# A change to a kernel

A Trainium2 kernel in Tile. Each change is traced through the code before it is run; then its result is given, and at the end why.

## The inputs

From the reference program:

~~~python
kernel_name = 'mk_perceiver_d4_seqx_r4_d57b8e'
~~~

The reference program's inputs, by name, type and shape:

~~~text
x: float32 [1, 128, 256]
ctx_1024: float32 [1, 12544, 256]
fside_SxS2_0: float32 [128, 12544]
fside_BxS2_0: float32 [1, 12544]
mask_BxS2_ik0: int32 [1, 12544]
mask_Bx1x1xS2_fk0: float32 [1, 1, 1, 12544]
L0_xattn_q_w: float32 [256, 256]
L0_xattn_q_b: float32 [256]
L0_xattn_k_w: float32 [256, 256]
L0_xattn_k_b: float32 [256]
L0_xattn_v_w: float32 [256, 256]
L0_xattn_v_b: float32 [256]
L0_attn_Wq: float32 [256, 256]
L0_attn_bq: float32 [256]
L0_attn_Wk: float32 [256, 256]
L0_attn_bk: float32 [256]
L0_attn_Wv: float32 [256, 256]
L0_attn_bv: float32 [256]
L0_ffn_Wg: float32 [256, 16]
L0_ffn_bg: float32 [16]
L0_ffn_w1: float32 [16, 256, 256]
L0_ffn_b1: float32 [16, 1]
L0_ffn_w2: float32 [16, 256, 256]
L0_ffn_b2: float32 [16, 1]
L0_ffn_w3: float32 [16, 256, 256]
L0_ffn_b3: float32 [16, 1]
L1_xattn_Wk: float32 [256, 256]
L1_xattn_bk: float32 [256]
L1_xattn_Wv: float32 [256, 256]
L1_xattn_bv: float32 [256]
L1_xattn_Wq: float32 [256, 256]
L1_xattn_bq: float32 [256]
L1_xattn_Wo: float32 [256, 256]
L1_xattn_bo: float32 [256]
L1_attn_Wq: float32 [256, 256]
L1_attn_Wk: float32 [256, 256]
L1_attn_Wv: float32 [256, 256]
L1_attn_Wb: float32 [256, 4]
L1_attn_conv_q_w: float32 [256, 4]
L1_attn_conv_k_w: float32 [256, 4]
L1_attn_conv_v_w: float32 [256, 4]
L1_attn_ms_w3: float32 [256, 3]
L1_attn_ms_w15: float32 [256, 15]
L1_attn_ms_w31: float32 [256, 31]
L1_attn_kernel_mix_w: float32 [192, 64]
L1_attn_channel_mixer_w: float32 [256, 256]
L1_attn_fusion_w1: float32 [268, 512]
L1_attn_fusion_b1: float32 [512]
L1_attn_fusion_w2: float32 [512, 12]
L1_attn_fusion_b2: float32 [12]
L1_attn_o_norm_w: float32 [64]
L1_attn_Wo: float32 [256, 256]
L1_ffn_gate_w: float32 [256, 8]
L1_ffn_w1: float32 [8, 256, 512]
L1_ffn_b1: float32 [8, 512]
L1_ffn_ln1_g: float32 [8, 512]
L1_ffn_ln1_b: float32 [8, 512]
L1_ffn_w2: float32 [8, 512, 256]
L1_ffn_b2: float32 [8, 256]
L1_ffn_ln_g: float32 [256]
L1_ffn_ln_b: float32 [256]
L2_xattn_wq: float32 [256, 256]
L2_xattn_bq: float32 [256]
L2_xattn_wk: float32 [256, 256]
L2_xattn_bk: float32 [256]
L2_xattn_wv: float32 [256, 256]
L2_xattn_bv: float32 [256]
L2_xattn_wo: float32 [256, 256]
L2_xattn_bo: float32 [256]
L2_attn_W: float32 [256, 768]
L2_ffn_w1: float32 [256, 1024]
L2_ffn_b1: float32 [1024]
L2_ffn_w2: float32 [1024, 256]
L2_ffn_b2: float32 [256]
L3_xattn_Wq: float32 [256, 256]
L3_xattn_bq: float32 [256]
L3_xattn_Wk: float32 [256, 256]
L3_xattn_bk: float32 [256]
L3_xattn_Wv: float32 [256, 256]
L3_xattn_bv: float32 [256]
L3_xattn_Wo: float32 [256, 256]
L3_xattn_bo: float32 [256]
L3_attn_ln_w: float32 [256]
L3_attn_ln_b: float32 [256]
L3_attn_w_qkv: float32 [768, 256]
L3_attn_w_out: float32 [256, 256]
L3_ffn_centroids: float32 [8, 256]
L3_ffn_ln_g: float32 [8, 256]
L3_ffn_ln_b: float32 [8, 256]
L3_ffn_w1: float32 [8, 1024, 256]
L3_ffn_b1: float32 [8, 1024]
L3_ffn_w2: float32 [8, 256, 1024]
L3_ffn_b2: float32 [8, 256]
~~~

## The kernel

This version passes the check below. Parts that the changes do not touch are left out, as marked.

~~~python
import math
from contextlib import ExitStack
import numpy as np
import concourse.bass as bass
import concourse.tile as tile
from concourse import mybir
from concourse._compat import with_exitstack
F32 = mybir.dt.float32
I32 = mybir.dt.int32
AF = mybir.ActivationFunctionType
ALU = mybir.AluOpType
AX = mybir.AxisListType
PSUM = bass.MemoryType.PSUM
DRAM = bass.MemoryType.DRAM
P = 128
D = 256
S2 = 12544
NKT = S2 // P
SB = 1024
ST = 512
NSB = -(-S2 // SB)
NST = -(-S2 // ST)
CROSS = ("l0x", "l1x", "l2x", "l3x")
# ... lines 24 to 33 left out
    ("l2x_qb", 4), ("l2x_kb", 2), ("l2f_b1", 8),
    ("l3x_qb", 4), ("l3x_kb", 2), ("l3a_w", 2), ("l3a_b", 2),
    ("l3f_c", 16), ("l3f_g", 16), ("l3f_b", 16), ("l3f_b1", 64), ("l3f_b2", 256),
]
ROWS = [
    ("l0x_vb", 256), ("l0a_vb", 256), ("l0f_b1", 16), ("l0f_b2", 16), ("l0f_b3", 16),
    ("l1x_vb", 256), ("l1x_ob", 256), ("l1a_fb2", 12), ("l1a_on", 64),
    ("l1f_lg", 256), ("l1f_lb", 256), ("l2x_vb", 256), ("l2x_ob", 256), ("l2f_b2", 256),
    ("l3x_vb", 256), ("l3x_ob", 256),
]
CONSTS = [("ident", 128), ("add_ge", 128), ("one_ge", 128), ("one_lt", 128), ("window", 128),
          ("cos", 64), ("sin", 64)]
def _offsets(table):
    out, at = {}, 0
    for name, n in table:
        out[name] = (at, n)
        at += n
    return out, at
COL_AT, NCOL = _offsets(COLS)
ROW_AT, NROW = _offsets(ROWS)
CONST_AT, NCONST = _offsets(CONSTS)
def _gelu_kinks():
    at = [0.25 * i for i in range(17)]
    even = [0.5 * a * math.erf(a / math.sqrt(2.0)) for a in at]
    slope = [(even[i + 1] - even[i]) / 0.25 for i in range(16)]
    return [(at[i], slope[i] - (slope[i - 1] if i else 0.0)) for i in range(16)]
class Net:
    def __init__(self, ctx, tc, io):
        self.tc, self.nc, self.io = tc, tc.nc, io
        nc = self.nc
        cp = ctx.enter_context(tc.tile_pool(name="const", bufs=1))
        self.small = ctx.enter_context(tc.tile_pool(name="small", bufs=2))
        self.xp = ctx.enter_context(tc.tile_pool(name="x", bufs=2))
# ... lines 67 to 73 stand in the diff
        self.cst = cp.tile([P, NCONST], F32, name="cst", tag="cst")
        nc.sync.dma_start(out=self.cst, in_=io["cst"])
        self.cols = cp.tile([P, NCOL], F32, name="cols", tag="cols")
        nc.scalar.dma_start(out=self.cols, in_=io["cols"])
        self.rows = cp.tile([P, NROW], F32, name="rows", tag="rows")
        nc.gpsimd.dma_start(out=self.rows, in_=io["rows"].to_broadcast([P, NROW]))
        self.eps = {}
        for e in (EPS, 1e-6):
            t = cp.tile([P, 1], F32, name=f"eps{len(self.eps)}", tag=f"eps{len(self.eps)}")
            nc.vector.memset(t, e)
            self.eps[e] = t
# ... lines 85 to 90 stand in the diff
    def col(self, name):
        at, n = COL_AT[name]
        return self.cols[:, at : at + n]
    def row(self, name):
        at, n = ROW_AT[name]
        return self.rows[:, at : at + n]
    def one(self, name):
        if self.every:
            self.count += 1
            if self.count % self.every == 0:
# ... lines 101 to 120 stand in the diff
                vx = self.dp.tile([4, P, n // P, 68], F32, name=f"{name}_vx{b}",
                                  tag=f"{name}_vx{b}")
                self.kx[name, b], self.vx[name, b] = kx, vx
# ... lines 124 to 130 stand in the diff
        name, b, n, row, kx = self.blocks[at]
        nc, s = self.nc, b * SB
        if b == 0:
            w = self.bp.tile([P, 1024], F32, name=f"{name}_kvw", tag="kvw", bufs=2)
            nc.sync.dma_start(out=w, in_=self.io[f"w_{name}_kv"])
            self.kvw[name] = w
        c = self.bp.tile([P, 2, SB], F32, name=f"{name}_c{b}", tag="ctx", bufs=2)
        nc.sync.dma_start(out=c[:, :, :n],
                          in_=self.io["ctxT"][:, s : s + n].rearrange("(c p) k -> p c k", p=P))
        self.ctx[name, b] = c
        for i, src in enumerate((self.io["ones"], row)):
            nc.gpsimd.dma_start(out=kx[:, i, :], in_=src[:, s : s + n].to_broadcast([16, n]))
    def project(self, at, name, b, n, kx, vx):
        nc = self.nc
        s = b * SB
        t = {}
        def keys(half, a, m, last):
            if half == 0 and a == 0:
                if at == 0:
                    self.load(0)
                self.load(at + 1)
            wk = self.kvw[name][:, 0:512].rearrange("p (c f) -> p c f", c=2)
            if a == 0:
                t["k"] = self.bp.tile([P, SB], F32, name=f"{name}_ks{b}_{half}", tag="kst")
            ps = self.bank(f"{name}_k{half}_{s + a}")
            self.mm(ps[:, :m], [wk[:, c, half * P : (half + 1) * P] for c in range(2)],
                    [self.ctx[name, b][:, c, a : a + m] for c in range(2)])
            nc.scalar.activation(t["k"][:, a : a + m], ps[:, :m], AF.Identity,
                                 bias=self.col(f"{name}_kb")[:, half : half + 1])
            if last:
                for h in range(8):
                    nc.gpsimd.dma_start(out=kx[8 * half + h, 2:18, :],
                                        in_=t["k"][16 * h : 16 * h + 16, :n])
        def values(a, last):
            wv = self.kvw[name][:, 512:1024].rearrange("p (c f) -> p c f", c=2)
            if a % 4 == 0:
                t["v"] = self.bp.tile([P, 4, 4, 68], F32, name=f"{name}_vs{b}_{a}", tag="vst")
                ones = t["v"].rearrange("p g a (j e) -> p (g a j) e", e=17)
                nc.gpsimd.memset(ones[:, :, 16:17], 1.0)
            ps = self.bank(f"{name}_v{s // P + a}")
            for i in range(2):
                self.mm(ps.rearrange("p (g i f) -> p g i f", g=4, i=2)[:, :, i, :],
                        [self.ctx[name, b][:, c, (a + i) * P : (a + i + 1) * P] for c in range(2)],
                        [wv[:, c, :].rearrange("p (g f) -> p g f", g=4) for c in range(2)])
            out = t["v"][:, :, a % 4 : a % 4 + 2, :].rearrange("p g a (j e) -> p g (a j) e", e=17)
            src = ps.rearrange("p (g j e) -> p g j e", g=4, e=16)
            if self.side:
                nc.scalar.copy(out[:, :, :, 0:16], src)
            else:
                nc.vector.tensor_copy(out[:, :, :, 0:16], src)
            if last or a % 4 == 2:
                lo = a // 4 * 4
                nc.gpsimd.dma_start(
                    out=vx[:, :, lo : a + 2, :].rearrange("g p a e -> p g (a e)"),
                    in_=t["v"][:, :, : a + 2 - lo, :].rearrange("p g a e -> p g (a e)"))
        out = []
# ... lines 187 to 195 stand in the diff
        while self.loaded < min(len(self.plan), at + 2):
            name, i = self.plan[self.loaded]
            src = self.io[name] if i is None else self.io[name][i]
            t = self.wp.tile([P, WT], F32, name=f"w{self.loaded}", tag="w")
            self.nc.gpsimd.dma_start(out=t[:, : src.shape[1]], in_=src)
            self.tiles[self.plan[self.loaded]] = t
            self.loaded += 1
        return self.tiles.pop(key)
    def rstd(self, var, eps, n, name):
        nc = self.nc
        s = self.small.tile([P, n], F32, name=f"{name}_s", tag=f"sd{n}")
        nc.scalar.activation(s, var, AF.Sqrt, bias=self.eps[eps])
        r = self.small.tile([P, n], F32, name=f"{name}_r", tag=f"rs{n}")
        nc.vector.reciprocal(r, s)
        return r
    def norm(self, out, x, name):
        nc = self.nc
        st = self.small.tile([P, nc.vector.BN_STATS_DIM], F32, name=f"{name}_st", tag="bnst")
        nc.vector.bn_stats(out=st, in_=x)
        mv = self.small.tile([P, nc.vector.BN_AGGR_DIM], F32, name=f"{name}_mv", tag="bnmv")
        nc.vector.bn_aggr(out=mv, in_=st)
        r = self.rstd(mv[:, 1:2], EPS, 1, name)
        nc.vector.tensor_scalar(out=out, in0=x, scalar1=mv[:, 0:1], scalar2=r,
                                op0=ALU.subtract, op1=ALU.mult)
    def transposed(self, pool, src, name, tag=None):
        nc = self.nc
        n = src.shape[1] // P
        out = pool.tile([P, n, P], F32, name=f"{name}T", tag=tag or f"{name}T")
        for at in range(0, n, 4):
            m = min(4, n - at)
            ps = self.one(f"{name}T_ps{at}")
            for j in range(m):
                nc.tensor.transpose(ps[:, j * P : (j + 1) * P],
                                    src[:, (at + j) * P : (at + j + 1) * P], self.ident)
# ... lines 230 to 233 left out
        xn = pool.tile([P, D], F32, name=f"{name}_xn", tag="xn")
        self.norm(xn, self.x, name)
        return xn, self.transposed(pool, xn, f"{name}_xn", tag="xnT")
    def mm(self, out, lhs, rhs):
        for i, (a, b) in enumerate(zip(lhs, rhs, strict=True)):
            self.nc.tensor.matmul(out, a, b, start=(i == 0), stop=(i == len(lhs) - 1))
    def softmax(self, pool, s, n, name, scale=1.0):
        nc = self.nc
        p, _, m = s.shape
        mx = self.small.tile([P, n], F32, name=f"{name}_mx", tag=f"smx{n}")[:p]
        nc.vector.tensor_reduce(out=mx, in_=s, axis=AX.X, op=ALU.max)
        nc.vector.tensor_tensor(out=s, in0=s, in1=mx.unsqueeze(2).to_broadcast([p, n, m]),
                                op=ALU.subtract)
        nc.scalar.activation(s, s, AF.Exp, scale=scale)
        sm = self.small.tile([P, n], F32, name=f"{name}_sm", tag=f"ssm{n}")[:p]
        nc.vector.tensor_reduce(out=sm, in_=s, axis=AX.X, op=ALU.add)
        rs = self.small.tile([P, n], F32, name=f"{name}_rs", tag=f"srs{n}")[:p]
        nc.vector.reciprocal(rs, sm)
        nc.vector.tensor_tensor(out=s, in0=s, in1=rs.unsqueeze(2).to_broadcast([p, n, m]),
                                op=ALU.mult)
    def first_max(self, pool, v, name):
        nc = self.nc
        mx = self.small.tile([P, 1], F32, name=f"{name}_m", tag="fm_m")
        nc.vector.tensor_reduce(out=mx, in_=v, axis=AX.X, op=ALU.max)
        order = self.small.tile([P, 8], F32, name=f"{name}_o", tag="fm_o")
        nc.vector.scalar_tensor_tensor(out=order, in0=v, scalar=mx, in1=self.rank8,
                                       op0=ALU.is_equal, op1=ALU.mult)
        nc.vector.tensor_reduce(out=mx, in_=order, axis=AX.X, op=ALU.max)
        hot = self.small.tile([P, 8], F32, name=f"{name}_h", tag=f"{name}_h")
        nc.vector.tensor_scalar(out=hot, in0=order, scalar1=mx, scalar2=None, op0=ALU.is_equal)
        return hot
    def add_to_x(self, parts, name):
        for i, part in enumerate(parts):
# ... lines 267 to 277 stand in the diff
            ep = es.enter_context(tc.tile_pool(name=f"{name}_e", bufs=2))
            w = self.weight((f"w_{name}", None))
            wq = w[:, 0:1024].rearrange("p (c f) -> p c f", c=2)
            wo = w[:, 1024:1536].rearrange("p (c f) -> p c f", c=2)
            xn, xnT = self.normed(pool, name)
            ps = self.bank(f"{name}_q")
            for g in range(4):
                self.mm(ps[:, g * P : (g + 1) * P], [wq[:, c, g * P : (g + 1) * P] for c in range(2)],
                        [xnT[:, c, :] for c in range(2)])
            qb = []
            for g in range(4):
                q = pool.tile([P, P], F32, name=f"{name}_qb{g}", tag=f"qb{g}")
                nc.vector.tensor_scalar(out=q, in0=ps[:, g * P : (g + 1) * P],
                                        scalar1=self.col(f"{name}_qb")[:, g : g + 1],
                                        scalar2=0.25, op0=ALU.add, op1=ALU.mult)
                qb.append(q)
            zero = pool.tile([1, P], F32, name=f"{name}_zero", tag="zero")
            nc.gpsimd.memset(zero, 0.0)
            lows = []
            for i in range(2):
                low = pool.tile([P, P], F32, name=f"{name}_low{i}", tag=f"low{i}")
                nc.gpsimd.memset(low, 0.0)
                lows.append(low)
            o = pool.tile([P, D], F32, name=f"{name}_o", tag="o")
            kt, vt, ft, gt, mxs, es_, acc = {}, {}, {}, {}, {}, {}, {}
            def fetch_k(k):
                g, i = divmod(k, NST)
                if g > 3:
                    return
# ... lines 307 to 313 stand in the diff
                        nc.sync.dma_start(out=t[32 * j : 32 * j + 18, :n],
                                          in_=self.kx[name, b][4 * g + j])
                    kt[g, b] = t
                if side:
                    f = ep.tile([P, ST], F32, name=f"{name}_f{k}", tag="f", bufs=3)
                    nc.sync.dma_start(out=f[:, :m], in_=self.io["fside"][:, s : s + m])
                    ft[k] = f
            def fetch_v(k):
                g, i = divmod(k, NST)
                if g > 3 or k < 0:
                    return
                s, m = i * ST, min(ST, S2 - i * ST)
# ... lines 326 to 331 stand in the diff
                if side:
                    f = ep.tile([P, ST // P, P], F32, name=f"{name}_g{k}", tag="ft", bufs=3)
                    nc.sync.dma_start(
# ... lines 335 to 361 stand in the diff
                    nc.vector.tensor_scalar(
                        out=lows[g % 2].rearrange("p (j r) -> p j r", r=32)[:, :, 0], in0=mx,
                        scalar1=-1.0, scalar2=None, op0=ALU.mult)
            def lower(g):
# ... lines 366 to 392 stand in the diff
                if i == 0:
                    acc[g] = self.psa.tile([P, 512], F32, name=f"{name}_acc{g}", tag="acc")
                    nc.tensor.matmul(acc[g][:, :P], zero, self.cst[0:1, :P], start=True,
                                     stop=False, skip_group_check=True)
                v, at, e = vt[g, s // SB], (s % SB) // P, es_.pop(k)
                for a in range(m // P):
                    for j in range(4):
                        nc.tensor.matmul(acc[g][32 * j : 32 * j + 17, :P],
                                         v[:, at + a, 17 * j : 17 * j + 17],
                                         e[:, j, a * P : (a + 1) * P], start=False,
                                         stop=(s // P + a == NKT - 1), skip_group_check=True)
                if i == NST - 1:
                    t = self.small.tile([P, P], F32, name=f"{name}_at{g}", tag="at")
                    nc.vector.tensor_copy(t, acc[g][:, :P])
                    acc[g] = t
            def finish(g):
                ps = self.bank(f"{name}_ot{g}")
                nc.tensor.transpose(ps[:, :P], acc[g], self.ident)
                oh = ps[:, :P].rearrange("p (h d) -> p h d", h=4)
                den = self.small.tile([P, 4], F32, name=f"{name}_dn{g}", tag="den")
                nc.vector.reciprocal(den, oh[:, :, 16])
                ov = o[:, g * 64 : (g + 1) * 64]
                nc.vector.tensor_tensor(out=ov.rearrange("p (h d) -> p h d", h=4),
# ... lines 416 to 443 stand in the diff
            nc.vector.tensor_tensor(out=o, in0=o, in1=self.row(f"{name}_vb"), op=ALU.add)
            self.every, self.side = 1, False
            if not project:
                self.add_to_x([o], name)
                return
            oT = self.transposed(pool, o, f"{name}_o", tag="oT")
            ps = self.one(f"{name}_pr")
            self.mm(ps[:, :D], [oT[:, c, :] for c in range(2)], [wo[:, c, :] for c in range(2)])
            self.add_to_x([ps[:, :D], self.row(f"{name}_ob")], name)
    def l0_attn(self):
        nc = self.nc
        with self.tc.tile_pool(name="l0a", bufs=1) as pool:
            w = self.weight(("w_l0a", None))
            wq, wk, wv = (w[:, i * 512 : (i + 1) * 512].rearrange("p (c f) -> p c f", c=2)
                          for i in range(3))
            xn, xnT = self.normed(pool, "l0a")
            xs = [xnT[:, c, :] for c in range(2)]
            qk = []
            for nm, wt, by in (("q", wq, 1.0 / 16.0), ("k", wk, 1.0)):
                ps = self.one(f"l0a_{nm}")
                t = pool.tile([P, 2, P], F32, name=f"l0a_{nm}T", tag=f"{nm}T")
                for f in range(2):
                    self.mm(ps[:, f * P : (f + 1) * P],
                            [wt[:, c, f * P : (f + 1) * P] for c in range(2)], xs)
                    nc.vector.tensor_scalar(out=t[:, f, :], in0=ps[:, f * P : (f + 1) * P],
                                            scalar1=self.col(f"l0a_{nm}b")[:, f : f + 1],
                                            scalar2=by, op0=ALU.add, op1=ALU.mult)
                qk.append(t)
            qT, kT = qk
            ps = self.one("l0a_v")
            self.mm(ps[:, :D], xs, [wv[:, c, :] for c in range(2)])
            v = pool.tile([P, D], F32, name="l0a_vs", tag="v")
            nc.vector.tensor_tensor(out=v, in0=ps[:, :D], in1=self.row("l0a_vb"), op=ALU.add)
# ... lines 477 to 485 left out
    def l0_ffn(self):
        nc = self.nc
        E = 16
        with self.tc.tile_pool(name="l0f", bufs=1) as pool, \
                self.tc.tile_pool(name="l0f_h", bufs=2) as hp:
# ... lines 491 to 510 left out
            gt = pool.tile([P, E, P], F32, name="l0f_gt", tag="gt")
            nc.vector.tensor_tensor(out=gt, in0=every, in1=own, op=ALU.is_gt)
# ... lines 513 to 516 left out
            nc.vector.tensor_tensor(out=gt, in0=gt, in1=every, op=ALU.add)
            rank = pool.tile([P, E], F32, name="l0f_rank", tag="rank")
            nc.vector.tensor_reduce(out=rank, in_=gt, axis=AX.X, op=ALU.add)
# ... lines 520 to 525 left out
            nc.vector.tensor_reduce(out=b3, in_=gb, axis=AX.X, op=ALU.add)
            acc = pool.tile([P, D], F32, name="l0f_acc", tag="acc")
            nc.vector.tensor_scalar(out=acc, in0=self.x, scalar1=b3, scalar2=None, op0=ALU.add)
            for e in range(E):
# ... lines 530 to 533 left out
                for i, bias in ((0, "l0f_b1"), (1, "l0f_b2")):
                    ps = self.one(f"l0f_h{e}_{i}")
# ... lines 536 to 538 left out
                    t = hp.tile([P, 2, P], F32, name=f"l0f_t{e}_{i}", tag=f"h{i}")
# ... lines 540 to 549 left out
    def l1_attn(self):
        nc = self.nc
        H, HD = 4, 64
        with self.tc.tile_pool(name="l1a", bufs=1) as pool, \
                self.tc.tile_pool(name="l1a_r", bufs=2) as rp:
# ... lines 555 to 600 left out
            nc.vector.tensor_reduce(out=ss, in_=sq, axis=AX.X, op=ALU.add)
# ... lines 602 to 612 left out
            for nm, src in (("q", qkn[:, 0:4, :]), ("k", qkn[:, 4:8, :]), ("b", kb)):
                ps = self.one(f"l1a_f{nm}")
                for h in range(H):
                    nc.tensor.transpose(ps[:HD, h * P : (h + 1) * P], src[:, h, :], self.ident)
# ... lines 617 to 635 left out
            for lvl in range(7):
                C, CT = sb(f"C{lvl}", "C", rp), sb(f"CT{lvl}", "CT", rp)
                for out, src, a in ((C, N, 0), (CT, NT, 1)):
                    nc.vector.tensor_tensor(
                        out=out, in0=src,
# ... lines 641 to 671 left out
            for i, n in enumerate((3, 15, 31)):
                mw = self.col(f"l1a_m{n}").rearrange("p (c j) -> p c j", c=2)
                for j in range(n):
                    at = 31 - n + j
                    for c in range(2):
                        out, src = cat[:, 2 * i + c, :], vp[:, c, at : at + P]
                        if j == 0:
                            nc.vector.tensor_scalar(out=out, in0=src, scalar1=mw[:, c, 0:1],
                                                    scalar2=None, op0=ALU.mult)
                        else:
                            nc.vector.scalar_tensor_tensor(out=out, in0=src,
                                                           scalar=mw[:, c, j : j + 1], in1=out,
                                                           op0=ALU.mult, op1=ALU.add)
            km = self.col("l1a_km").rearrange("p (i d) -> p i d", i=4)
            ps = self.one("l1a_y")
            for h, parts in enumerate((((0, 0), (1, 1)), ((1, 2), (2, 3)),
                                       ((3, 0), (4, 1)), ((4, 2), (5, 3)))):
                q = (h % 2) * HD
                self.mm(ps[q : q + HD, (h // 2) * P : (h // 2 + 1) * P],
                        [km[:, i, :] for _, i in parts], [cat[:, c, :] for c, _ in parts])
# ... lines 692 to 697 left out
            nc.vector.tensor_reduce(out=gx, in_=mix.rearrange("p m (h d) -> p (m h) d", d=HD),
                                    axis=AX.X, op=ALU.add, apply_absolute_value=True)
# ... lines 700 to 710 left out
            for f in range(4):
                fs = slice(f * P, (f + 1) * P)
# ... lines 713 to 724 left out
            for k in range(3):
                wk = wts[:, :, k : k + 1].to_broadcast([P, H, HD])
                part = mix[:, k, :].rearrange("p (h d) -> p h d", d=HD)
                if k == 0:
                    nc.vector.tensor_tensor(out=o, in0=part, in1=wk, op=ALU.mult)
                else:
                    t = rp.tile([P, H, HD], F32, name=f"l1a_ot{k}", tag="ot")
                    nc.vector.tensor_tensor(out=t, in0=part, in1=wk, op=ALU.mult)
# ... lines 733 to 736 left out
            nc.vector.tensor_reduce(out=ms, in_=osq, axis=AX.X, op=ALU.add)
# ... lines 738 to 748 left out
    def l1_ffn(self):
        nc = self.nc
        E = 8
        with self.tc.tile_pool(name="l1f", bufs=1) as pool, \
                self.tc.tile_pool(name="l1f_h", bufs=2) as hp:
# ... lines 754 to 771 left out
            nc.vector.tensor_reduce(out=sm, in_=comb, axis=AX.X, op=ALU.add)
# ... lines 773 to 778 left out
            for e in range(E):
# ... lines 780 to 789 left out
                for f in range(4):
                    fs = slice(f * P, (f + 1) * P)
                    nc.tensor.transpose(ps[:, fs], h[:, fs], self.ident)
                for f in range(4):
                    nc.scalar.activation(hT[:, f, :], ps[:, f * P : (f + 1) * P], AF.Gelu,
                                         scale=self.col("l1f_g")[:, e * 4 + f : e * 4 + f + 1],
# ... lines 796 to 815 left out
    def l2_attn(self):
        nc = self.nc
        with self.tc.tile_pool(name="l2a", bufs=1) as pool:
# ... lines 819 to 822 left out
            for i, nm in enumerate("qk"):
# ... lines 824 to 830 left out
                qk.append(t)
# ... lines 832 to 856 left out
    def l2_ffn(self):
        nc = self.nc
        with self.tc.tile_pool(name="l2f", bufs=1) as pool, \
                self.tc.tile_pool(name="l2f_r", bufs=2) as rp:
# ... lines 861 to 864 left out
            for i in range(2):
                ps = self.one(f"l2f_h{i}")
                for f in range(4):
                    ws = slice((4 * i + f) * P, (4 * i + f + 1) * P)
# ... lines 869 to 884 left out
            for i, (at, c) in enumerate(_gelu_kinks()):
# ... lines 886 to 906 left out
    def l3_attn(self):
        nc = self.nc
        H, HD = 4, 64
        with self.tc.tile_pool(name="l3a", bufs=1) as pool:
# ... lines 911 to 934 left out
            half = HD // 2
            for o, i in ((slice(0, half), slice(half, HD)), (slice(half, HD), slice(0, half))):
# ... lines 937 to 941 left out
            for i, nm in enumerate("qk"):
# ... lines 943 to 948 left out
                feat.append(t)
# ... lines 950 to 957 left out
            self.softmax(pool, s, H, "l3a", scale=1.0 / math.sqrt(HD))
# ... lines 959 to 969 left out
    def l3_ffn(self):
        nc = self.nc
        E = 8
        with self.tc.tile_pool(name="l3f", bufs=1) as pool, \
                self.tc.tile_pool(name="l3f_h", bufs=2) as hp:
# ... lines 975 to 990 left out
            for e in range(E):
# ... lines 992 to 994 left out
                for c in range(2):
                    at = slice(e * 2 + c, e * 2 + c + 1)
# ... lines 997 to 1001 left out
                ps = [self.one(f"l3f_h{e}_{i}") for i in range(2)]
# ... lines 1003 to 1010 left out
                ps = self.one(f"l3f_o{e}")
                self.mm(ps[:, :D], [h[:, f, :] for f in range(8)], [w2[:, f, :] for f in range(8)])
                nc.vector.scalar_tensor_tensor(out=acc, in0=ps[:, :D], scalar=gate[:, e : e + 1],
                                               in1=acc, op0=ALU.mult, op1=ALU.add)
            x = self.xp.tile([P, D], F32, name="l3f_xo", tag="x")
            nc.vector.tensor_copy(x, acc)
            self.x = x
    def masked_keys(self):
        nc = self.nc
        m = self.small.tile([NKT, P], I32, name="imask", tag="imask", bufs=1)
        nc.scalar.dma_start(out=m, in_=self.io["imask"])
        f = self.small.tile([NKT, P], F32, name="fmask", tag="fmask", bufs=1)
        nc.vector.tensor_scalar(out=f, in0=m, scalar1=0.0, scalar2=None, op0=ALU.is_gt)
        row = self.dp.tile([NKT, P], F32, name="mask_row", tag="mask_row")
        nc.scalar.dma_start(out=row, in_=f)
        return row.rearrange("(o a) p -> o (a p)", o=1)
    STEPS = {
        "l0x": ["w_l0x"], "l0a": ["w_l0a"], "l0f": [("w_l0f", e) for e in range(16)],
        "l1x": ["w_l1x"], "l1a": ["w_l1a0", "w_l1a1"], "l1f": [("w_l1f", e) for e in range(8)],
        "l2x": ["w_l2x"], "l2a": ["w_l2a"], "l2f": ["w_l2f1", "w_l2f2"],
        "l3x": ["w_l3x"], "l3a": ["w_l3a"],
        "l3f": [(n, e) for e in range(8) for n in ("w_l3f1", "w_l3f2")],
    }
    def run(self, steps):
        nc = self.nc
        for s in steps:
            self.plan += [w if isinstance(w, tuple) else (w, None) for w in self.STEPS[s]]
        self.rank8 = self.small.tile([P, 8], F32, name="rank8", tag="rank8", bufs=1)
        for i in range(8):
            nc.vector.memset(self.rank8[:, i : i + 1], float(8 - i))
        names = [n for n in CROSS if n in steps]
        rows = {"l1x": self.io["pad"], "l2x": self.io["ones"], "l3x": self.io["fmask"]}
        if "l0x" in names:
# ... lines 1044 to 1056 stand in the diff
            "l3a": self.l3_attn,
            "l3f": self.l3_ffn,
        }
        for s in steps:
            do[s]()
@with_exitstack
def kernel_body(ctx: ExitStack, tc: tile.TileContext, io, out, steps=tuple(Net.STEPS)):
    net = Net(ctx, tc, io)
    net.run(steps)
    tc.nc.sync.dma_start(out=out, in_=net.x)
def _chunks(w):
    n = w.shape[0] // P
    return w.reshape(n, P, -1).transpose(1, 0, 2).reshape(P, -1)
def _col(v, rows=P):
    return np.ascontiguousarray(v.reshape(-1, rows).T)
def _padded(v, lead=(0.0, 0.0)):
    v = v.reshape(16, 16, -1)
    out = np.zeros((16, 32, v.shape[2]), np.float32)
    out[:, 0], out[:, 1], out[:, 2:18] = lead[0], lead[1], v
    return out.reshape(512, -1)
def _constants():
    t = np.arange(P)
    row, col = t[:, None], t[None, :]
    inv = (1.0 / 10000.0 ** (np.arange(0, 64, 2, dtype=np.float32) / np.float32(64))).astype(np.float32)
    ang = (t[:, None].astype(np.float32) * inv[None, :]).astype(np.float32)
    sin = np.sin(ang)
    c = {
        "ident": row == col,
        "add_ge": np.where(col >= row, 0.0, NEG),
        "one_ge": col >= row,
        "one_lt": col < row,
        "window": np.where((row >= col) & (row - col < 32), 0.0, NEG),
        "cos": np.tile(np.cos(ang), 2),
        "sin": np.concatenate([-sin, sin], 1),
    }
    cst = np.concatenate([c[n].astype(np.float32) for n, _ in CONSTS], 1)
    lv = []
    for k in range(7):
        s = 1 << k
        lv.append((row // (2 * s) == col // (2 * s)) & ((row // s) % 2 == 1) & ((col // s) % 2 == 0))
    lv = np.stack([np.stack(lv), np.stack([m.T for m in lv])])
    return cst, np.ascontiguousarray(lv.transpose(2, 0, 1, 3).reshape(P, -1).astype(np.float32))
def _device_arrays(I):
# ... lines 1100 to 1102 left out
    ctx = I["ctx_1024"][0]
    a["ctxT"] = ctx.T
# ... lines 1105 to 1108 left out
    a["fmask"] = I["mask_Bx1x1xS2_fk0"].reshape(1, S2)
    a["cst"], a["levels"] = _constants()
    cat = lambda *ws: np.concatenate([_chunks(w) for w in ws], 1)
    a["ones"] = np.ones((1, S2), f32)
    def cross(name, q, k, v, o=None):
        a[f"w_{name}"] = cat(*(_padded(q.T).T,) if o is None else (_padded(q.T).T, o))
        a[f"w_{name}_kv"] = cat(k, v)
    cross("l0x", I["L0_xattn_q_w"].T, I["L0_xattn_k_w"].T, I["L0_xattn_v_w"].T)
    cross("l1x", *(I[f"L1_xattn_W{k}"] for k in "qkvo"))
    cross("l2x", *(I[f"L2_xattn_w{k}"] for k in "qkvo"))
    cross("l3x", *(I[f"L3_xattn_W{k}"] for k in "qkvo"))
# ... lines 1120 to 1133 left out
    km = I["L1_attn_kernel_mix_w"]
    z = np.zeros((64, 64), f32)
    km = np.concatenate([km[0:128], np.concatenate([km[128:192], z]),
                         np.concatenate([z, km[0:64]]), km[64:192]], 1)
    c = {
# ... lines 1139 to 1144 left out
        "l1a_wb": _chunks(I["L1_attn_Wb"]), "l1a_km": km, "l1a_fw1x": I["L1_attn_fusion_w1"][D:],
# ... lines 1146 to 1157 left out
    for name, (at, n) in COL_AT.items():
# ... lines 1159 to 1170 left out
    a["rows"] = np.concatenate([I[r[n]].reshape(1, -1) for n, _ in ROWS], 1)
# ... lines 1172 to 1186 left out
~~~

## The check

Each version is built for the chip and then run in the instruction-level simulator with its race detector on. The run must end, and the outputs must be finite and agree with the reference within bounds. A version can fail by a data race, a semaphore race, a deadlock, NaN or inf, wrong values, a read of memory that it has not written, or a refusal by the build. The simulator fills memory that was never written with NaN and refuses most reads of bytes that still belong to an earlier tile. Tile gives a tile its slot at its first write; tiles of one tag take their slots in the order in which the code first writes them, while other ready work may be reordered; a deadlock over slots is found when the kernel is built. The race detector takes semaphore waits and drains, with what follows from them, as order. Queue order serves between TensorE's matmuls and transposes, except in the row-tile case below; on another engine it does not order a compute instruction's write after an earlier compute instruction's read, whatever the distance. It also counts as data races, when nothing orders them, two engines on one PSUM bank and 32-partition quadrant, reads included; two matmuls from different row tiles of one tiling mode into one bank and quadrant; and two Pool instructions in which different Q7 cores both read or both write the same 16 partitions, the cores being counted from each operand's start partition. A wait on an engine's compute instruction covers its earlier compute instructions. Most reads of SBUF or PSUM bytes last written under another tensor's name are refused, padding included.

## Change 1, to the kernel above

~~~diff
--- before.py
+++ after.py
@@ -67,7 +67,7 @@
         self.wp = ctx.enter_context(tc.tile_pool(name="w", bufs=3))
         self.bp = ctx.enter_context(tc.tile_pool(name="bg", bufs=2))
         self.dp = ctx.enter_context(tc.tile_pool(name="scratch", bufs=1, space=DRAM))
-        self.ps1 = ctx.enter_context(tc.tile_pool(name="ps1", bufs=7, space=PSUM))
+        self.ps1 = ctx.enter_context(tc.tile_pool(name="ps1", bufs=1, space=PSUM))
         self.psa = ctx.enter_context(tc.tile_pool(name="psa", bufs=1, space=PSUM))
         self.x = self.xp.tile([P, D], F32, name="x0", tag="x")
         nc.sync.dma_start(out=self.x, in_=io["x"])
@@ -85,6 +85,7 @@
         self.ident = self.const("ident")
         self.plan, self.tiles, self.loaded = [], {}, 0
         self.jobs, self.every, self.count, self.side = [], 0, 0, False
+        self.turn, self.done = 0, set()
     def const(self, name):
         at, n = CONST_AT[name]
         return self.cst[:, at : at + n]
@@ -101,20 +102,21 @@
                 self.pump(1)
         return self.bank(name)
     def bank(self, name):
-        return self.ps1.tile([P, 512], F32, name=name, tag="one")
+        self.turn = (self.turn + 1) % 7
+        return self.ps1.tile([P, 512], F32, name=name, tag=f"bank{self.turn}")
     def pump(self, n):
         for _ in range(n):
             if self.jobs:
-                self.jobs.pop(0)[1]()
-    def until(self, name, block):
-        at = (CROSS.index(name), min(block, NSB - 1))
-        while self.jobs and self.jobs[0][0] <= at:
+                key, job = self.jobs.pop(0)
+                job()
+                self.done.add(key)
+    def until(self, *key):
+        while key not in self.done:
             self.pump(1)
     def projections(self, names, mask_rows):
         self.kx, self.vx, self.kvw, self.ctx, self.blocks = {}, {}, {}, {}, []
-        for l, name in enumerate(CROSS):
-            if name not in names:
-                continue
+        for name in names:
+            late = []
             for b in range(NSB):
                 n = min(SB, S2 - b * SB)
                 kx = self.dp.tile([16, 18, n], F32, name=f"{name}_kx{b}", tag=f"{name}_kx{b}")
@@ -124,7 +126,8 @@
                 at = len(self.blocks)
                 self.blocks.append((name, b, n, mask_rows[name], kx))
                 for part in self.project(at, name, b, n, kx, vx):
-                    self.jobs.append(((l, b), part))
+                    (late if b >= NSB - 2 and part[0][2][0] == "v" else self.jobs).append(part)
+            self.jobs += late
     def load(self, at):
         if at >= len(self.blocks):
             return
@@ -187,9 +190,13 @@
         for half in range(2):
             for a in range(0, n, 512):
                 m = min(512, n - a)
-                out.append(lambda half=half, a=a, m=m: keys(half, a, m, a + m == n))
+                last = a + m == n
+                key = (name, b, "k" if half and last else f"k{half}{a}")
+                out.append((key, lambda half=half, a=a, m=m, last=last: keys(half, a, m, last)))
         for a in range(0, n // P, 2):
-            out.append(lambda a=a: values(a, a + 2 == n // P))
+            last = a + 2 == n // P
+            key = (name, b, "v" if last else f"v{a}")
+            out.append((key, lambda a=a, last=last: values(a, last)))
         return out
     def weight(self, key):
         at = self.plan.index(key)
@@ -267,11 +274,12 @@
             x = self.xp.tile([P, D], F32, name=f"{name}_x{i}", tag="x")
             self.nc.vector.tensor_tensor(out=x, in0=self.x, in1=part, op=ALU.add)
             self.x = x
-    def cross(self, name, side=False, project=True, rate=(0.0,) * 5):
+    def cross(self, name, side=False, project=True, rate=(0.0,) * 5, burst={}):
         nc, tc = self.nc, self.tc
         self.every = 0
         self.side = side
         lead = NST + 2
+        batch = 1 if side else 2
         with ExitStack() as es:
             pool = es.enter_context(tc.tile_pool(name=f"{name}_p", bufs=1))
             kp = es.enter_context(tc.tile_pool(name=f"{name}_k", bufs=3))
@@ -307,7 +315,7 @@
                 s, m = i * ST, min(ST, S2 - i * ST)
                 if s % SB == 0:
                     b = s // SB
-                    self.until(name, b)
+                    self.until(name, b, "k")
                     n = min(SB, S2 - b * SB)
                     t = kp.tile([P, SB], F32, name=f"{name}_kt{g}_{b}", tag="kt", bufs=17)
                     for j in range(4):
@@ -326,6 +334,7 @@
                 if s % SB == 0:
                     b = s // SB
                     n = min(SB, S2 - b * SB)
+                    self.until(name, b, "v")
                     v = kp.tile([P, SB // P, 68], F32, name=f"{name}_vt{g}_{b}", tag="vt")
                     nc.sync.dma_start(out=v[:, : n // P, :], in_=self.vx[name, b][g])
                     vt[g, b] = v
@@ -335,27 +344,33 @@
                         out=f[:, : m // P, :],
                         in_=self.io["fsideT"][s : s + m, :].rearrange("(a p) q -> p a q", p=P))
                     gt[k] = f
-            def maxima(k):
+            def score_s(k, heads):
                 g, i = divmod(k, NST)
                 s, m = i * ST, min(ST, S2 - i * ST)
-                if i == 0:
+                if g not in mxs:
                     mxs[g] = pool.tile([P, 4, NST], F32, name=f"{name}_mxs{g}", tag="mxs", bufs=2)
                 t, at = kt[g, s // SB], s % SB
-                banks = [self.bank(f"{name}_s{k}_{j}") for j in range(4)]
-                for j in range(4):
-                    r = slice(32 * j, 32 * j + 18)
-                    nc.tensor.matmul(banks[j][:, :m], qb[g][r, :], t[r, at : at + m],
-                                     start=True, stop=True)
-                for j in range(4):
-                    if side:
-                        junk = ep.tile([P, ST], F32, name=f"{name}_j{k}_{j}", tag="junk", bufs=1)
-                        nc.vector.tensor_tensor_reduce(
-                            out=junk[:, :m], in0=banks[j][:, :m], in1=ft[k][:, :m], scale=1.0,
-                            scalar=-3.0e38, op0=ALU.add, op1=ALU.max,
-                            accum_out=mxs[g][:, j, i : i + 1])
-                    else:
-                        nc.vector.tensor_reduce(out=mxs[g][:, j, i : i + 1], in_=banks[j][:, :m],
-                                                axis=AX.X, op=ALU.max)
+                banks = {j: self.bank(f"{name}_s{k}_{j}") for j in heads}
+                def products():
+                    for j in heads:
+                        r = slice(32 * j, 32 * j + 18)
+                        nc.tensor.matmul(banks[j][:, :m], qb[g][r, :], t[r, at : at + m],
+                                         start=True, stop=True)
+                def drain():
+                    for j in heads:
+                        if side:
+                            junk = ep.tile([P, ST], F32, name=f"{name}_j{k}_{j}", tag="junk",
+                                           bufs=1)
+                            nc.vector.tensor_tensor_reduce(
+                                out=junk[:, :m], in0=banks[j][:, :m], in1=ft[k][:, :m], scale=1.0,
+                                scalar=-3.0e38, op0=ALU.add, op1=ALU.max,
+                                accum_out=mxs[g][:, j, i : i + 1])
+                        else:
+                            nc.vector.tensor_reduce(out=mxs[g][:, j, i : i + 1],
+                                                    in_=banks[j][:, :m], axis=AX.X, op=ALU.max)
+                return products, drain
+            def raised(k):
+                g, i = divmod(k, NST)
                 if i == NST - 1:
                     mx = self.small.tile([P, 4], F32, name=f"{name}_mx{g}", tag="mx")
                     nc.vector.tensor_reduce(out=mx, in_=mxs[g], axis=AX.X, op=ALU.max)
@@ -366,27 +381,50 @@
                 ps = self.bank(f"{name}_mr{g}")
                 nc.tensor.matmul(ps[:, :P], lows[g % 2], self.ident, start=True, stop=True)
                 nc.vector.tensor_tensor(out=qb[g], in0=qb[g], in1=ps[:, :P], op=ALU.add)
-            def exps(k):
+            def score_t(k, heads):
                 g, i = divmod(k, NST)
                 s, m = i * ST, min(ST, S2 - i * ST)
                 t, at = kt[g, s // SB], s % SB
-                banks = [self.bank(f"{name}_t{k}_{j}") for j in range(4)]
-                for a in range(m // P):
-                    for j in range(4):
-                        r = slice(32 * j, 32 * j + 18)
-                        nc.tensor.matmul(banks[j][:, a * P : (a + 1) * P],
-                                         t[r, at + a * P : at + (a + 1) * P], qb[g][r, :],
-                                         start=True, stop=True)
-                e = ep.tile([P, 4, ST], F32, name=f"{name}_e{k}", tag="e", bufs=2)
-                for j in range(4):
-                    src = banks[j][:, :m]
-                    if side:
-                        nc.vector.tensor_tensor(
-                            out=e[:, j, :m], in0=src,
-                            in1=gt[k][:, : m // P, :].rearrange("p a q -> p (a q)"), op=ALU.add)
-                        src = e[:, j, :m]
-                    nc.scalar.activation(e[:, j, :m], src, AF.Exp)
-                es_[k] = e
+                banks = {j: self.bank(f"{name}_t{k}_{j}") for j in heads}
+                if k not in es_:
+                    es_[k] = ep.tile([P, 4, ST], F32, name=f"{name}_e{k}", tag="e",
+                                     bufs=batch + 1)
+                e = es_[k]
+                def products():
+                    for a in range(m // P):
+                        for j in heads:
+                            r = slice(32 * j, 32 * j + 18)
+                            nc.tensor.matmul(banks[j][:, a * P : (a + 1) * P],
+                                             t[r, at + a * P : at + (a + 1) * P], qb[g][r, :],
+                                             start=True, stop=True)
+                def drain():
+                    for j in heads:
+                        src = banks[j][:, :m]
+                        if side:
+                            nc.vector.tensor_tensor(
+                                out=e[:, j, :m], in0=src,
+                                in1=gt[k][:, : m // P, :].rearrange("p a q -> p (a q)"),
+                                op=ALU.add)
+                            src = e[:, j, :m]
+                        nc.scalar.activation(e[:, j, :m], src, AF.Exp)
+                return products, drain
+            def scores(ke, km):
+                if ke is None and km is None:
+                    return
+                if ke is None:
+                    sets = [[score_s(km, (0, 1, 2, 3))]]
+                elif km is None:
+                    sets = [[score_t(ke, (0, 1, 2, 3))]]
+                else:
+                    sets = [[score_t(ke, (0, 1)), score_s(km, (2, 3))],
+                            [score_s(km, (0, 1)), score_t(ke, (2, 3))]]
+                for part in sets:
+                    for products, _ in part:
+                        products()
+                    for _, drain in part:
+                        drain()
+                if km is not None:
+                    raised(km)
             def values(k):
                 g, i = divmod(k, NST)
                 s, m = i * ST, min(ST, S2 - i * ST)
@@ -416,28 +454,33 @@
                                         in0=oh[:, :, 0:16],
                                         in1=den.unsqueeze(2).to_broadcast([P, 4, 16]),
                                         op=ALU.mult)
-            layer, due = CROSS.index(name), 0.0
-            n_own = 4 * 2 * NSB - 4
+            due, total, waiting = 0.0, 4 * NST, []
+            n_own = sum(1 for b in range(NSB) for _ in range(min(SB, S2 - b * SB) // 128))
             with tc.manual_schedule():
                 for k in (0, 1):
                     fetch_k(k)
-                for at in range(4 * NST + lead + 2):
+                for at in range(total + lead + 2):
                     fetch_k(at + 2)
                     fetch_v(at + 2 - lead)
-                    if 0 <= at - lead < 4 * NST:
-                        exps(at - lead)
-                    if at < 4 * NST:
-                        maxima(at)
-                    if at < 4 * NST + 1 and at % NST == 0 and at > 0:
+                    ke = at - lead if 0 <= at - lead < total else None
+                    km = at if at < total else None
+                    scores(ke, km)
+                    if 0 < at <= total and at % NST == 0:
                         lower(at // NST - 1)
-                    left = sum(1 for (l, _), _ in self.jobs if l == layer)
-                    self.pump(min(left, max(0, min(n_own, 4 * (at + 6)) - (n_own - left))))
+                    left = sum(1 for (n, _, _), _ in self.jobs if n == name)
+                    goal = min(n_own - 5, 4 * (at + 6)) if at < lead else n_own
+                    self.pump(min(left, max(0, goal - (n_own - left))))
+                    self.pump(burst.get(at - lead, 0))
                     due += rate[min(4, max(0, at - 2) // NST)]
-                    if due >= 2.0:
-                        self.pump(2)
-                        due -= 2.0
-                    if 0 <= at - lead - 1 < 4 * NST:
-                        values(at - lead - 1)
+                    while due >= 1.0:
+                        self.pump(1)
+                        due -= 1.0
+                    if waiting and (len(waiting) >= batch or waiting[-1] % NST == NST - 1):
+                        for k in waiting:
+                            values(k)
+                        waiting = []
+                    if ke is not None:
+                        waiting.append(ke)
                     g, i = divmod(at - lead - 1 - NST, NST)
                     if i == 0 and 0 <= g < 4:
                         finish(g)
@@ -1044,13 +1087,14 @@
             rows["l0x"] = self.masked_keys()
         self.projections(names, rows)
         do = {
-            "l0x": lambda: self.cross("l0x", project=False, rate=(0.0, 0.15, 0.15, 0.15, 0.15)),
+            "l0x": lambda: self.cross("l0x", project=False, rate=(0.0, 0.12, 0.12, 0.12, 0.12),
+                                      burst={0: 2, 1: 2}),
             "l0a": self.l0_attn,
             "l0f": self.l0_ffn,
-            "l1x": lambda: self.cross("l1x", side=True, rate=(0.25, 1.0, 1.0, 1.0, 0.5)),
+            "l1x": lambda: self.cross("l1x", side=True, rate=(0.25, 1.0, 1.0, 1.0, 0.2)),
             "l1a": self.l1_attn,
             "l1f": self.l1_ffn,
-            "l2x": lambda: self.cross("l2x", rate=(0.75, 0.0, 0.0, 0.0, 0.0)),
+            "l2x": lambda: self.cross("l2x", burst={0: 3, 1: 3, 25: 2, 50: 2, 75: 2}),
             "l2a": self.l2_attn,
             "l2f": self.l2_ffn,
             "l3x": lambda: self.cross("l3x"),
~~~

### Trace

1. The hunks in order.
 - Pool `ps1`: `bufs=7` becomes `bufs=1`, and `bank` rotates over tags `bank0`..`bank6`.
 - `turn` and `done` are added.
 - `pump` records keys, and `until` loops on a key.
 - `projections` sets aside `late`, the value jobs of the last two blocks of a layer.
 - `project` attaches the keys.
 - `cross` gains `burst` and `batch`; `fetch_k` waits on "k" and `fetch_v` on "v".
 - `maxima` and `exps` become `score_s`, `score_t` and `scores`. Tag `e` gets `batch + 1` slots.
 - The step loop gets new pump goals and batched `values`.
 - `run` gets new rates and bursts.

2. PSUM space. Seven tags of one slot each at [P, 512] F32 are 2 KiB per partition apiece, so seven banks. `psa` has tag `acc` with one slot, the eighth. The Trainium skill's PSUM page gives 8 banks, so it fits.

3. Can `until` spin for ever? `while key not in self.done` with an empty job list would. Keys: S2 = 12544 gives NSB = 13; blocks 0..11 have n = 1024 and block 12 has n = 256. For n = 1024 the half 1, a = 512 job has `a + m == n`, so it gets "k". For n = 256, half 1, a = 0 gets "k". Values: a = 6 satisfies `a + 2 == 8`; for block 12, a = 0 satisfies `a + 2 == 2`. Every block yields one "k" and one "v", so the loop ends.

4. Counts. Jobs per layer: 12 × (4 + 4) + 2 + 1 = 99. `n_own` sums n // 128: 12 × 8 + 2 = 98. The disagreement: with left = 99, `goal - (n_own - left)` is goal + 1, so one extra job is pumped; at `goal = n_own` it equals left. With `goal = n_own - 5 = 93`, 94 jobs run, and 99 - 94 = 5 remain, exactly the late ones (4 values of block 11, 1 of block 12). No harm from the count.

5. Score pairing. In the middle, `sets` makes eight tiles on seven tags, so the eighth shares a tag with the first. Its first write is in the second part's `products`, after the first part's `drain` has read the first tile in code order. That is one slot released by earlier code, so it is safe. Within one part, heads in different row tiles go to different banks. `mxs[g]` and `es_[k]` are made once under `not in` guards, and each head fills its own columns. Both halves of `e` are written before `values` pops it.

6. Slots of `e` with batch 2. ke = 0 and ke = 1 leave waiting = [0, 1]; ke = 2 writes a third `e`, then values(0) and values(1) run, waiting = [2]. Three live, three slots. At ke = 25 waiting = [24] and 24 % 25 == 24 flushes it. For `side`, batch 1 needs two and has two.

7. Slots of `vt` (three). At ke = 4, fetch_v(6) writes block 3 while block 1 waits with k = 2, 3 and block 2 serves 4, 5: three live, and block 0 was finished at ke = 2. At ke = 23, blocks 11, 12 and the next group's 0 are live. At ke = 27 it is blocks 0, 1 and 2. It holds. The last flush is at at = 127 and finish(3) at at = 128, the last trip of `range(100 + 27 + 2)`. finish(0) at ke = 26 follows values(24) at ke = 25. All close.

8. Now the late jobs and the tiles they read. A values job reads `self.ctx[name, b]`. That tile is written in `load` by `self.bp.tile([P, 2, SB], F32, ..., tag="ctx", bufs=2)`, a DMA on `nc.sync`. `keys` with half = 0 and a = 0 runs `self.load(at + 1)`. Old order: keys 11, values 11, then keys 12 with load(13); ctx 11 had no reader left. New order for l0x: keys 11 (load(12) writes ctx 12), keys 12, then values 11 and 12. The first job of block 12 calls load(13), which is l1x block 0: `at >= len(self.blocks)` is false since there are 52 blocks.

9. Live ctx tiles at load(13): l0x 11, still to be read by four late values; l0x 12, still to be read by its own keys and one late value; and the new l1x 0. Three tiles, two slots. The new tile's first write needs the slot of ctx 11, whose release depends on all of its accessors, the late values included. Question: can those still run ahead of the write?

10. When they are issued. For l0x the goal at `at` is min(93, 4 × (at + 6)); at at = 17 it is 92, so 93 jobs have run, and job 94 follows at at = 18. Block 12's first key job is number 93 (88 jobs of blocks 0..10, 4 keys of block 11, then it), pumped at at = 17 at the latest. fetch_k's `until` adds nothing before that. The five late jobs come only once `at < lead` fails, at at = 27. Until then burst (starting at at = 27) and rate (0.0 in the first band) pump nothing.

11. Between the two, the sync queue also carries K fetches: at at = 20, fetch_k(22) issues kt[0, 11], behind the ctx write issued at at = 17. score_s(22) on TensorE at at = 22 reads kt[0, 11], and TensorE reaches the late values only at at = 27. Kept in code order, the cycle is closed: the ctx write waits for values 11, values 11 sits behind score_s(22) on TensorE, score_s(22) waits for kt[0, 11], and kt[0, 11] sits behind the ctx write. All of this stands inside `with tc.manual_schedule():`.

12. Could reordering break the cycle? A free scheduler could issue kt[0, 11] ahead of the ctx write, because that fetch does not need it. `manual_schedule` by its name fixes the order as written; its code is not printed. In that reading no slot can be given to the write at its place, which the build would find.

13. Other `bp` tags: `kvw` holds l0x and l1x in two slots, and l2x's comes after l0x's last values. `vst` in a late block allocates in sequence with its own DMA. These close.

14. Weighing. No race, uninitialized read or illegal operand came up. The one fault is three live `ctx` tiles on two slots, met first in l0x at block 12's first key job, and repeated for l1x and l2x. The forecast is a slot deadlock found at build; the remaining doubt is whether the scheduler may reorder.

Verdict before the run: it deadlocks (chance of passing: 14 in 100).

### Result

The version deadlocked.

~~~text
DeadlockException: Deadlock detected!
Tile w4_7177 (needed by I-7178, InstDMACopy from kernel.py::207) is waiting for a slot of tag 'w' of pool 'w' (bufs=3); all of that tag's slots are held by w1_220, w2_6936, w3_7128.
Tile l1x_c0_1324 (needed by I-1325, InstDMACopy from kernel.py::141) is waiting for a slot of tag 'ctx' of pool 'bg' (bufs=2); all of that tag's slots are held by l0x_c11_1175, l0x_c12_1272.
If the tiles on a line above must be live at the same time, raise bufs= for their tag or give some of them another tag.
  line 1227, in kernel: with tile.TileContext(nc) as tc:
~~~

## Trying a fix

Step 9 found it: `l1x_c0` is load(13)'s tile, and `l0x_c11` and `l0x_c12` hold both `ctx` slots. The `w4` line follows from it, since `w1` stays held for l0a. Block 0 of the next layer must be loaded after the late values.

~~~diff
--- before.py
+++ after.py
@@ -152,5 +152,6 @@
                 if at == 0:
                     self.load(0)
-                self.load(at + 1)
+                if b < NSB - 1:
+                    self.load(at + 1)
             wk = self.kvw[name][:, 0:512].rearrange("p (c f) -> p c f", c=2)
             if a == 0:
@@ -187,4 +188,6 @@
                     out=vx[:, :, lo : a + 2, :].rearrange("g p a e -> p g (a e)"),
                     in_=t["v"][:, :, : a + 2 - lo, :].rearrange("p g a e -> p g (a e)"))
+            if last and b == NSB - 1:
+                self.load(at + 1)
         out = []
         for half in range(2):
~~~

Block 12's only values job is the last job of its layer, so the load at its end takes the slot of block 11, whose readers all stand earlier. Within a layer two `ctx` tiles suffice, because block 10's values are not late. The next layer's first keys still follow its load, and `kvw` keeps two live. No memory is added. The remaining risk is a second fault in the new scores or bank rotation that the deadlock hid. Chance of passing: 85 in 100.

The patched version passed the check.

The pass confirms that the load guard and the moved load break the slot cycle, though the patched version was not run on a chip. It cures the fault. "must be loaded after the late values" asks too much: load(13)'s DMA has to wait only for block 11's four, since block 12's one reads the other slot. The patch gives up the prefetch of the next layer's block 0 ahead of them; the start of block 12's values job is an earlier place.

## Why change 1 failed

The rule is Tile's: a slot is taken at first write, as the check says, and a tile's release depends on all of its accessors, also those that the code places later. In the kernel before the change all of block 11's values preceded block 12's keys, so the prefetch in the first key job found a `ctx` slot with no reader left.

On a chip. The build stops while the instructions are being ordered, so no program exists and nothing reaches a chip.

The trace in hindsight. Steps 8 to 11 decided it, and they hold: block 12's first key job is number 93 (11 × 8 + 4 + 1) at `at` = 17, while the five late jobs wait for `at` = 27.

Step 12 rested on the name `manual_schedule`, whose code is not printed; the result settles that no reordering rescued the build. Step 14's "repeated for l1x and l2x" was not tested alone: the build stopped at l0x, and the patched version moves the load at every layer's end. The trace did not foresee the `w` line, which is gone with the same patch.

To carry over. When jobs are moved later in a queue, recount for each pool tag which tiles those jobs still read when a prefetch left in its old place first writes the next tile, and compare with `bufs`.
